# A change to a kernel

A Trainium2 kernel in Tile for eight cores. Each change is traced through the code before it is run; then its result is given, and at the end why.

## The inputs

From the reference program:

~~~python
kernel_name = 'mk_seq_preln_d2_jaxref_r8_3d6d4e'
~~~

The reference program's inputs, by name, type and shape, before any split over the cores:

~~~text
L0_attn_x: bfloat16 [1, 2048, 128]
L0_attn_w_qkv: bfloat16 [384, 128]
L0_attn_w_proj: bfloat16 [128, 128]
L0_attn_q_norm_w: bfloat16 [8]
L0_attn_k_norm_w: bfloat16 [8]
L0_ffn_w_freq_real: bfloat16 [128, 128]
L0_ffn_w_freq_imag: bfloat16 [128, 128]
L0_ffn_bias: bfloat16 [128]
L1_attn_Wq: bfloat16 [128, 128]
L1_attn_bq: bfloat16 [128]
L1_attn_Wk: bfloat16 [128, 128]
L1_attn_bk: bfloat16 [128]
L1_attn_Wv: bfloat16 [128, 128]
L1_attn_bv: bfloat16 [128]
L1_attn_Wo: bfloat16 [128, 128]
L1_attn_bo: bfloat16 [128]
L1_attn_stdp: bfloat16 [16]
L1_ffn_Wq: bfloat16 [128, 2560]
L1_ffn_Wkv: bfloat16 [128, 5120]
L1_ffn_Ws: bfloat16 [128, 40]
L1_ffn_Wd: bfloat16 [128, 40]
L1_ffn_Wo: bfloat16 [64, 640]
~~~

## The kernel

This version passes the check below. Parts that the changes do not touch are left out, as marked.

~~~python
import numpy as np
import ml_dtypes
import concourse.bass as bass
from concourse import mybir
from concourse.ap import AP
F32 = mybir.dt.float32
BF = mybir.dt.bfloat16
F16 = mybir.dt.float16
FR = mybir.dt.float32r
ALU = mybir.AluOpType
ACTF = mybir.ActivationFunctionType
AX = mybir.AxisListType
GROUPS = [list(range(8))]
NEG = -30000.0
LO_SUM = 1e-30
HI_SUM = 1e25
I32 = mybir.dt.int32
CORE = ("core_a", "core_b", "hbm")
def input_shard_spec():
    return {
        "L1_ffn_Wq": (None, CORE),
    }
def bc(ap, shape):
    return ap.to_broadcast(list(shape))
def fast_path(tc, nc, ins, out):
    V, S, G, T, SP = nc.vector, nc.scalar, nc.gpsimd, nc.tensor, nc.sync
    PE_ONLY = {mybir.EngineType.PE}
    S.preload_act_table_set("natural_log_exp_and_others")
    x = ins["L0_attn_x"]
    ident_np = np.eye(128, dtype=np.float32)
    maskT_np = np.where(np.arange(128)[:, None] > np.arange(128)[None, :], NEG, 0.0)
    keep_np = np.where(np.arange(128)[:, None] > np.arange(128)[None, :], 0.0, 1.0)
    cst_np = np.concatenate([ident_np, keep_np, maskT_np.T, maskT_np, np.ones((128, 2))], 1).astype(ml_dtypes.bfloat16)
    t = np.arange(2048, dtype=np.float32)
    fr = (32.0 ** (-np.arange(0, 8, 2, dtype=np.float32) / 8)).astype(np.float32)
    ang = (t[:, None] * fr[None]).astype(np.float32)
    c_, s_ = np.cos(ang), np.sin(ang)
    cs_np = np.concatenate([c_, c_, s_, s_], 1).astype(np.float32).reshape(16, 128, 16).transpose(1, 0, 2).copy()
    n = np.arange(128)
    th = 2 * np.pi * ((n[:, None] * n[None]) % 128) / 128
    blk = np.kron(np.eye(16), np.ones((8, 8)))
    c0_np = np.cos(th)
    c0_np[0, :] = 0.0
    dft_np = np.concatenate([np.cos(th), np.sin(th), blk, ident_np, c0_np, ident_np - 1.0 / 128], 1).astype(np.float32)
    perm_np = np.zeros((48, 112), np.float32)
    for g in range(4):
        for d in range(8):
            perm_np[g * 8 + d, g * 8 + d] = 1.0
            perm_np[g * 8 + d, 32 + g * 8 + d] = 1.0
            perm_np[g * 8 + (d + 4) % 8, 64 + g * 8 + d] = -1.0 if d < 4 else 1.0
    for d in range(16):
        perm_np[32 + d, 96 + d] = 1.0
# ... lines 53 to 57 left out
    fold_np = np.zeros((128, 18), np.float32)
    for m_ in range(4):
        for i_ in range(17):
            fold_np[32 * m_ + i_, 9 * (m_ // 2) + i_ % 9] = 1.0
    fold_d = nc.inline_tensor(fold_np, "k_fold")
    zero_d = nc.inline_tensor(np.zeros((64, 4096), ml_dtypes.bfloat16), "k_zero")
    with tc.sbuf_pool(name="cp", bufs=1) as cp, tc.sbuf_pool(name="wk", bufs=2) as wk:
        xs = cp.tile([128, 16, 128], BF, name="xs")
# ... lines 66 to 68 left out
        w3 = cp.tile([48, 128], BF, name="w3")
        cst = cp.tile([128, 514], BF, name="cst")
        perm = cp.tile([48, 112], F32, name="perm")
        cs_sb = cp.tile([128, 16, 16], F32, name="cs_sb")
        fold = cp.tile([128, 18], F32, name="fold")
        qkw = cp.tile([128, 2, 8], BF, name="qkw")
        wcol = cp.tile([48, 1], BF, name="wcol")
        wq3 = ins["L0_attn_w_qkv"].rearrange("(s r) d -> s r d", s=3)
        qn_, kn_ = ins["L0_attn_q_norm_w"], ins["L0_attn_k_norm_w"]
        S.dma_start(out=cst[:], in_=cst_d[:])
        S.dma_start(out=perm[:], in_=perm_d[:])
# ... lines 80 to 83 left out
        S.dma_start(out=xs[:, 4:8, :], in_=xv[:, 4:8, :])
        SP.dma_start(out=cs_sb[:], in_=cs_d[:])
        SP.dma_start(out=qkw[:, 0, :], in_=qn_.partition_broadcast(128))
        SP.dma_start(out=qkw[:, 1, :], in_=kn_.partition_broadcast(128))
        SP.dma_start(out=fold[:], in_=fold_d[:])
        for c in range(2, 4):
            S.dma_start(out=xs[:, 4 * c:4 * c + 4, :], in_=xv[:, 4 * c:4 * c + 4, :])
        dft = cp.tile([128, 768], F32, name="dft")
        SP.dma_start(out=dft[:], in_=dft_d[:])
        sq = {}
        for nm in ["L0_ffn_w_freq_real", "L0_ffn_w_freq_imag", "L0_attn_w_proj", "L1_attn_Wo"]:
            sq[nm] = cp.tile([128, 128], BF, name=nm)
            SP.dma_start(out=sq[nm][:], in_=ins[nm][:, :])
        kvqw = cp.tile([128, 3, 128], BF, name="kvqw")
        for i, nm in enumerate(["L1_attn_Wk", "L1_attn_Wv", "L1_attn_Wq"]):
            SP.dma_start(out=kvqw[:, i, :], in_=ins[nm][:, :])
        bia = cp.tile([128, 5, 128], BF, name="bia")
        for i, nm in enumerate(["L0_ffn_bias", "L1_attn_bk", "L1_attn_bv", "L1_attn_bq", "L1_attn_bo"]):
            SP.dma_start(out=bia[:, i, :], in_=ins[nm].partition_broadcast(128))
        stdb = cp.tile([128, 1], BF, name="stdb")
        std = ins["L1_attn_stdp"]
        SP.dma_start(out=stdb[:], in_=AP(std.tensor, 0, [[1, 16], [0, 8], [1, 1]]))
        xo = cp.tile([128, 2, 128], BF, name="xo")
        SP.dma_start(out=xo[:], in_=x[0][bass.ds(pid * 256, 256), :].rearrange("(a p) d -> p a d", a=2))
        wcf = cp.tile([128, 960], BF, name="wcf")
# ... lines 109 to 111 left out
        wgb = cp.tile([128, 80], BF, name="wgb")
        SP.dma_start(out=wgb[:, 0:40], in_=ins["L1_ffn_Wd"][:, :])
        SP.dma_start(out=wgb[:, 40:80], in_=ins["L1_ffn_Ws"][:, :])
        wos = cp.tile([128, 3, 128], BF, name="wos")
# ... lines 116 to 124 left out
        QT = cp.tile([128, 2048], F16, name="QT")
        KT = cp.tile([128, 2048], F16, name="KT")
        stg = cp.tile([128, 16, 4, 64], F16, name="stg")
        va = cp.tile([128, 784], FR, name="va")
        va4 = va[:, 96:640].rearrange("p (t h f) -> p t h f", t=16, h=2)
        onef = cp.tile([128, 784], F32, name="onef")
        mc = cp.tile([128, 128], F16, name="mc")
        oh2 = [cp.tile([128, 512], F32, name=f"oh{i}") for i in range(2)]
        V.memset(stg[:], 0.0)
        V.memset(stg[:, :, 2:4, 32:33], 1.0)
        KQ = cp.tile([128, 16, 2, 128], BF, name="KQ")
        SP.dma_start(out=KQ[64:128].rearrange("p t a f -> p (t a f)"), in_=zero_d[:])
        G.memset(onef[:], 1.0)
        G.tensor_copy(va[:], onef[:])
        G.memset(mc[:], 0.0)
        for i in range(2):
            G.memset(oh2[i][:], 0.0)
        ident16 = cp.tile([128, 128], F16, name="ident16")[:]
        V.tensor_copy(ident16, ident)
        epsc = cp.tile([128, 3], F32, name="epsc")
# ... lines 145 to 147 left out
        wpT = cp.tile([128, 128], F32, name="wpT")
        woT = cp.tile([128, 128], F32, name="woT")
        kvqT = cp.tile([128, 384], F32, name="kvqT")
        Mf = cp.tile([128, 128], F32, name="Mf")
        wg = cp.tile([128, 80], F32, name="wg")
        wgc = cp.tile([128, 80], F32, name="wgc")
        Os = cp.tile([128, 8, 16, 2], F32, name="Os")
        recs = cp.tile([128, 48], F32, name="recs")
        with tc.psum_pool(name="psA", bufs=1) as ps, tc.manual_schedule(engines=PE_ONLY):
            def xtile(dtype=F32):
                return ps.tile([128, 1024 if dtype == F32 else 2048], dtype, name="X", tag="X", bufs=2)
            def misc(dtype=F32):
                return ps.tile([128, 512 if dtype == F32 else 1024], dtype, name="Z", tag="A", bufs=4)
            zer = cp.tile([128, 272], BF, name="zer")
            G.memset(zer[:], 0.0)
            wm = cp.tile([48, 1], F32, name="wm")
            V.reduce_sum(wm[:], w3[:], axis=AX.X)
            V.tensor_scalar(wm[:], wm[:], 1.0 / 128, None, ALU.mult)
            wc = cp.tile([48, 128], F32, name="wc")
            V.tensor_scalar(wc[:], w3[:], wm[:], None, ALU.subtract)
            wcw = cp.tile([48, 128], F32, name="wcw")
            V.tensor_scalar(wcw[0:32, :], wc[0:32, :], wcol[0:32, :], None, ALU.mult)
            def weights_T():
                pw = misc()
                T.matmul(pw[:, 0:32], wc[:], perm[:, 0:32], start=True, stop=True)
                T.matmul(pw[:, 32:96], wcw[0:32, :], perm[0:32, 32:96], start=True, stop=True)
                T.matmul(pw[:, 96:112], wc[:], perm[:, 96:112], start=True, stop=True)
                V.tensor_copy(wcT[:, 0, :], pw[:, 0:112])
                V.tensor_tensor(wcT[:, 1, :], pw[:, 0:112], wcT[:, 0, :], ALU.subtract)
            wcT = cp.tile([128, 2, 112], F16, name="wcT")
            xT = cp.tile([128, 2048], BF, name="xT")
            ve = cp.tile([128, 16], F32, name="ve")
            rst = cp.tile([128, 16], F32, name="rst")
            def prep_x(c):
                pt = xtile(BF)
                for i in range(4):
                    T.transpose(pt[:, i * 128:(i + 1) * 128], xs[:, 4 * c + i, :], ident)
                S.copy(xT[:, c * 512:(c + 1) * 512], pt[:, 0:512])
                st = wk.tile([128, 4, 6], F32, name="st")
                mv = wk.tile([128, 4, 2], F32, name="mv")
                for i in range(4):
                    V.bn_stats(st[:, i, :], xs[:, 4 * c + i, :])
                    V.bn_aggr(mv[:, i, :], st[:, i, :])
                cv = ve[:, 4 * c:4 * c + 4]
                G.tensor_scalar(cv, mv[:, :, 1], 1e-5, None, ALU.add)
            def prep_z(c):
                cv = ve[:, 4 * c:4 * c + 4]
                z = misc()
                zv = z[:, 0:448].rearrange("p (t f) -> p t f", t=4)
                for i in range(4):
                    tok = xT[:, (4 * c + i) * 128:(4 * c + i + 1) * 128]
                    for k in range(2):
                        T.matmul(zv[:, i, :], tok, wcT[:, k, :], start=(k == 0), stop=(k == 1))
                sqv = wk.tile([128, 4, 32], F32, name="sqv")
                S.activation(sqv[:], zv[:, :, 0:32], ACTF.Square)
                ss = wk.tile([128, 4, 4], F32, name="ss")
                V.tensor_reduce(ss[:], sqv[:].rearrange("p t (g d) -> p t g d", d=8), AX.X, ALU.add)
                ee = wk.tile([128, 4], F32, name="ee")
                G.tensor_scalar(ee[:], cv, 1e-6, None, ALU.mult)
                uu = wk.tile([128, 5, 4], F32, name="uu")
                V.scalar_tensor_tensor(uu[:, 0:4, :], ss[:], 0.125, bc(ee[:].unsqueeze(2), [128, 4, 4]), ALU.mult, ALU.add)
                G.tensor_copy(uu[:, 4, :], cv)
                S.activation(uu[:], uu[:], ACTF.Ln)
                rr = wk.tile([128, 5, 4], F32, name="rr")
                S.activation(rr[:], uu[:], ACTF.Exp, scale=-0.5)
                m1 = wk.tile([128, 4, 4, 8], F32, name="m1")
                m2 = wk.tile([128, 4, 4, 8], F32, name="m2")
                csl = cs_sb[:, 4 * c:4 * c + 4, :].unsqueeze(2)
                V.tensor_tensor(m1[:], zv[:, :, 32:64].rearrange("p t (g d) -> p t g d", d=8),
                                bc(csl[:, :, :, 0:8], [128, 4, 4, 8]), ALU.mult)
                V.tensor_tensor(m2[:], zv[:, :, 64:96].rearrange("p t (g d) -> p t g d", d=8),
                                bc(csl[:, :, :, 8:16], [128, 4, 4, 8]), ALU.mult)
                V.tensor_tensor(m1[:], m1[:], m2[:], ALU.add)
                qn = wk.tile([128, 4, 4, 8], F32, name="qn")
                V.tensor_tensor(qn[:], m1[:], bc(rr[:, 0:4, :].unsqueeze(3), [128, 4, 4, 8]), ALU.mult)
                sg4 = stg[:, 4 * c:4 * c + 4]
                V.tensor_copy(sg4[:, :, :, 0:8], qn[:])
                V.tensor_tensor(sg4[:, :, :, 24:32], qn[:], sg4[:, :, :, 0:8], ALU.subtract)
                G.tensor_copy(sg4[:, :, 0:2, 16:24], sg4[:, :, 0:2, 0:8])
                G.tensor_copy(sg4[:, :, 2:4, 8:16], sg4[:, :, 2:4, 0:8])
                G.tensor_copy(sg4[:, :, 0:2, 8:16], sg4[:, :, 0:2, 24:32])
                G.tensor_copy(sg4[:, :, 2:4, 16:24], sg4[:, :, 2:4, 24:32])
                vf = wk.tile([128, 4, 2, 8], F32, name="vf")
                V.tensor_tensor(vf[:], zv[:, :, 96:112].rearrange("p t (h d) -> p t h d", h=2),
                                bc(rr[:, 4, :].unsqueeze(2).unsqueeze(3), [128, 4, 2, 8]), ALU.mult)
                G.tensor_copy(va4[:, 4 * c:4 * c + 4, :, 0:8], vf[:])
                G.tensor_tensor(va4[:, 4 * c:4 * c + 4, :, 9:17], vf[:], va4[:, 4 * c:4 * c + 4, :, 0:8], ALU.subtract)
            def prep_t(c):
                pt2 = xtile(F16)
                for i in range(4):
                    T.transpose(pt2[:, i * 128:(i + 1) * 128], stg[:, 4 * c + i, 0:2].rearrange("p g f -> p (g f)"), ident16)
                    T.transpose(pt2[:, 1024 + i * 128:1152 + i * 128], stg[:, 4 * c + i, 2:4].rearrange("p g f -> p (g f)"), ident16)
                cc = slice(c * 512, (c + 1) * 512)
                V.tensor_copy(QT[:, cc], pt2[:, 0:512])
                if c == 0:
                    S.copy(KT[:, cc], pt2[:, 1024:1536])
                else:
                    V.tensor_copy(KT[:, cc], pt2[:, 1024:1536])
# ... lines 246 to 248 left out
            qkm = cp.tile([128, 4], F32, name="qkm")
# ... lines 250 to 252 left out
            def warm(n):
                pw_ = xtile()
                for _ in range(n):
                    T.matmul(pw_[:, 0:384], ident, cst[:, 0:384], start=True, stop=True)
# ... lines 257 to 261 left out
            sg1 = cp.tile([128, 1], F32, name="sg1")
            wr = cp.tile([128, 3, 128], F32, name="wr")
            uv = cp.tile([128, 2, 128], F32, name="uv")
            kvqf = cp.tile([128, 3, 128], F32, name="kvqf")
            kvqm = cp.tile([128, 3], F32, name="kvqm")
            Cc, Sc, C0 = dft[:, 0:128], dft[:, 128:256], dft[:, 512:640]
            def side0():
                G.tensor_copy(wr[:, 0, :], sq["L0_ffn_w_freq_real"][:])
                G.tensor_copy(wr[:, 1, :], sq["L0_ffn_w_freq_imag"][:])
                G.tensor_scalar(wr[:, 2, :], wr[:, 0, :], -1.0, None, ALU.mult)
                G.tensor_copy(wg[:], wgb[:])
                G.tensor_copy(sg1[:], stdb[:])
                S.activation(sg1[:], sg1[:], ACTF.Exp, scale=-1.0)
                G.tensor_scalar(sg1[:], sg1[:], 1.0, None, ALU.add)
                V.reciprocal(sg1[:], sg1[:])
                V.tensor_reduce(kvqm[:], kvqw[:], AX.X, ALU.add)
                G.tensor_scalar(kvqm[:], kvqm[:], 1.0 / 128, None, ALU.mult)
                G.tensor_tensor(kvqf[:], kvqw[:], bc(kvqm[:].unsqueeze(2), [128, 3, 128]), ALU.subtract)
            def first_rows():
                pm0 = xtile()
                for h in range(2):
                    T.matmul(pm0[:, h * 512:h * 512 + 128], QT[64 * h:64 * h + 64, 0:128], KT[64 * h:64 * h + 64, 0:128], start=True, stop=True)
                for h in range(2):
                    T.matmul(pm0[:, h * 512:h * 512 + 128], ident, maskq, start=False, stop=True, skip_group_check=True)
                V.tensor_reduce(mc[:, 32:97:64], pm0[:].rearrange("p (h k) -> p h k", h=2)[:, :, 0:128], AX.X, ALU.max, negate=True)
                pt0 = misc(F16)
                T.transpose(pt0[:, 0:128], mc[:], ident16)
                V.tensor_copy(QT[32:33, 0:128], pt0[32:33, 0:128])
                V.tensor_copy(QT[96:97, 0:128], pt0[96:97, 0:128])
            accs_ = []
            def score(c, grp):
                p = xtile()
                W = 0
                for (j, off, q0, w) in grp:
                    for h in range(2):
                        hs = slice(64 * h, 64 * h + 64)
                        T.matmul(p[:, h * 512 + off:h * 512 + off + w], KT[hs, j * 128:(j + 1) * 128],
                                 QT[hs, c * 512 + q0:c * 512 + q0 + w], start=True, stop=True)
                    if j == 0 and c == 0:
                        for h in range(2):
                            T.matmul(p[:, h * 512:h * 512 + 128], ident, cst[:, 384:512], start=False, stop=True, skip_group_check=True)
                    W = max(W, off + w)
                P = wk.tile([128, 2, 512], FR, name="P", bufs=6)
                S.activation(P[:, :, 0:W], p[:].rearrange("p (h f) -> p h f", h=2)[:, :, 0:W], ACTF.Exp)
                for (j, off, q0, w) in grp:
                    if j >= 4 * c and j > 0:
                        V.scalar_tensor_tensor(P[:, :, off:off + 128], P[:, :, off:off + 128], 3e38,
                                               bc(keep.unsqueeze(1), [128, 2, 128]), ALU.min, ALU.mult)
                return P
            def values(c, grp, P):
                for (j, off, q0, w) in grp:
                    if j == 0:
                        accs_[:] = [ps.tile([128, 512], F32, name="acc", tag="A", bufs=4) for _ in range(4)]
                    for h in range(2):
                        for half in range(2):
                            m = 2 * h + half
                            ks = slice(64 * half, 64 * half + 64)
                            v0 = 96 + (2 * j + h) * 17 - 32 * m
                            T.matmul(accs_[m][:, q0:q0 + w], va[ks, v0:v0 + 128], P[ks, h, off:off + w],
                                     start=(j == 0), stop=True, skip_group_check=True)
            def gather_heads(c):
                oh = oh2[c % 2]
                for m in range(4):
                    rs = slice(32 * m, 32 * m + 17)
                    if c == 3 and m % 2:
                        S.copy(oh[rs, :], accs_[m][rs, :])
                    else:
                        V.tensor_copy(oh[rs, :], accs_[m][rs, :])
                def fold_mm():
                    po = xtile()
                    pov = po[:, 0:72].rearrange("p (t h f) -> p t h f", t=4, h=2)
                    for t_ in range(4):
                        T.matmul(po[:, t_ * 18:t_ * 18 + 18], oh[:, t_ * 128:(t_ + 1) * 128], fold[:], start=True, stop=True)
                    rv = recs[:, 8 * c:8 * c + 8].rearrange("p (t h f) -> p t h f", t=4, h=2)
                    V.reciprocal(rv, pov[:, :, :, 8:9])
                    for a in range(2):
                        V.tensor_tensor(Os[:, 2 * c:2 * c + 2, :, a].rearrange("p s (h d) -> p s h d", h=2),
                                        pov[:, a::2, :, 0:8], bc(rv[:, a::2], [128, 2, 2, 8]), ALU.mult)
                return fold_mm
            seq = []
            for c in range(4):
                gl = [[(j, 0, 0, 512)] for j in range(4 * c + 1)]
                gl.append([(4 * c + 1, 0, 128, 384), (4 * c + 3, 384, 384, 128)])
                gl.append([(4 * c + 2, 0, 256, 256)])
                for k, grp in enumerate(gl):
                    seq.append((c, grp, k == len(gl) - 1))
            hooks = {2: [lambda: prep_t(1)], 5: [lambda: prep_t(2)], 11: [lambda: prep_t(3)]}
            prep_t(0)
            first_rows()
            prep_z(2)
            prep_z(3)
            side0()
            pend, folds = [], []
            hold = [0]
            def retire():
                c, grp, last, P = pend.pop(0)
                values(c, grp, P)
                if last:
                    folds.append([3, gather_heads(c)])
                    hold[0] = 2
            for k, (c, grp, last) in enumerate(seq):
                for f in hooks.pop(k, []):
                    f()
                pend.append((c, grp, last, score(c, grp)))
                if hold[0]:
                    hold[0] -= 1
                else:
                    for _ in range(2):
                        if len(pend) > 2 and not hold[0]:
                            retire()
                for f in folds:
                    f[0] -= 1
                while folds and folds[0][0] <= 0:
                    folds.pop(0)[1]()
            while pend:
                retire()
            for f in folds:
                f[1]()
        with tc.psum_pool(name="psR", bufs=1) as ps, tc.manual_schedule(engines=PE_ONLY):
            def atile(dtype=F32):
                return ps.tile([128, 512 if dtype == F32 else 1024], dtype, name="A", tag="A", bufs=6)
            def warm(src, n):
                pw_ = ps.tile([128, 512], F32, name="W", tag="W", bufs=1)
                for _ in range(n):
                    T.matmul(pw_[:, 0:128], identf, src, start=True, stop=True)
            OR0 = cp.tile([128, 8, 32], F32, name="OR0")
            with tc.collective(replica_groups=GROUPS, shared_outs=[OR0[:]], sems=1) as cc:
                nn = cc.remote_dma_broadcast_einops(OR0[:], Os[:].rearrange("p s f a -> p (s f a)"), remote_sem=cc.sems[0], rearrange="R p (S f) -> S p R f")
                cc.wait_inc(cc.sems[0], nn, acquire=[OR0[:]])
            def tr_w(dst, src, scale=None):
                pt = atile(BF if src.dtype == BF else F32)
                T.transpose(pt[:, 0:128], src, ident if src.dtype == BF else identf)
                if scale is None:
                    S.copy(dst, pt[:, 0:128])
                else:
                    S.activation(dst, pt[:, 0:128], ACTF.Copy, scale=scale)
            def side1():
                pu = atile()
                T.matmul(pu[:, 0:128], wr[:, 0, :], C0, start=True, stop=False)
                T.matmul(pu[:, 0:128], wr[:, 1, :], Sc, start=False, stop=True)
                T.matmul(pu[:, 128:256], wr[:, 1, :], C0, start=True, stop=False)
                T.matmul(pu[:, 128:256], wr[:, 2, :], Sc, start=False, stop=True)
                S.copy(uv[:, 0, :], pu[:, 0:128])
                S.activation(uv[:, 1, :], pu[:, 128:256], ACTF.Copy, scale=-1.0)
            def side2():
                pm = atile()
                T.matmul(pm[:, 0:128], uv[:, 0, :], Cc, start=True, stop=False)
                T.matmul(pm[:, 0:128], uv[:, 1, :], Sc, start=False, stop=True)
                S.activation(Mf[:], pm[:, 0:128], ACTF.Copy, scale=1.0 / 128)
            def side3():
                pg = atile()
                T.matmul(pg[:, 0:80], dft[:, 640:768], wg[:], start=True, stop=True)
                S.copy(wgc[:], pg[:, 0:80])
            sides = [lambda: tr_w(wpT[:], sq["L0_attn_w_proj"][:]), side1, side3, side2,
                     lambda: tr_w(kvqT[:, 0:128], kvqf[:, 0, :]),
# ... lines 417 to 422 left out
            def stats(src):
                st = wk.tile([128, 2, 6], F32, name="lst")
                mv = wk.tile([128, 2, 2], F32, name="lmv")
                rs = wk.tile([128, 2], F32, name="lrs", bufs=4)
                for a in range(2):
                    V.bn_stats(st[:, a, :], src[:, a, :])
                    V.bn_aggr(mv[:, a, :], st[:, a, :])
                S.activation(rs[:], mv[:, :, 1], ACTF.Ln, bias=epsc[:, 0:1])
                S.activation(rs[:], rs[:], ACTF.Exp, scale=-0.5)
                return mv, rs
            def rowsT(src, nm, dst=None):
                pt = atile()
                for a in range(2):
                    T.transpose(pt[:, a * 128:(a + 1) * 128], src[:, a, :], identf)
                xT_ = cp.tile([128, 256], F32, name=nm)
                S.copy(xT_[:], pt[:, 0:256])
                return xT_
# ... lines 440 to 445 left out
            oT = cp.tile([128, 256], F32, name="oT")
# ... lines 447 to 449 left out
            x1 = cp.tile([128, 2, 128], F32, name="x1")
# ... lines 451 to 454 left out
            x1b = cp.tile([128, 2, 128], F32, name="x1b")
            G.tensor_tensor(x1b[:], x1[:], bc(bia[:, 0:1, :], [128, 2, 128]), ALU.add)
            pa = atile()
            x2 = cp.tile([128, 2, 128], F32, name="x2")
# ... lines 459 to 466 left out
            x2b = cp.tile([128, 2, 128], F32, name="x2b")
# ... lines 468 to 474 left out
            kvu = cp.tile([128, 2, 257], F32, name="kvu")
# ... lines 476 to 479 left out
            ke = cp.tile([128, 2, 128], F32, name="ke")
            S.activation(ke[:], kvu[:, :, 0:128], ACTF.Exp)
            kr = cp.tile([128, 2, 128], F32, name="kr")
            V.tensor_scalar(kr[:], kvu[:, :, 0:128], 0.0, None, ALU.max)
            kk = cp.tile([128, 2, 128], F32, name="kk")
# ... lines 485 to 488 left out
            kvm = cp.tile([128, 128], F32, name="kvm")
            V.tensor_tensor(kvm[:], pkk[:, 0:128], blkm, ALU.mult)
            kvs = cp.tile([128, 9], F32, name="kvs")
            S.copy(kvs[:, 8:9], pkk[:, 128:129])
            V.tensor_reduce(kvs[:, 0:8], kvm[:].rearrange("p (h v) -> p v h", v=8), AX.X, ALU.add)
            kvr = cp.tile([128, 8, 9], F32, name="kvr")
# ... lines 495 to 497 left out
            qu = cp.tile([128, 2, 128], F32, name="qu")
            for a in range(2):
                V.scalar_tensor_tensor(qu[:, a, :], pq[:, a * 128:(a + 1) * 128], r2[:, a:a + 1], bia[:, 3, :], ALU.mult, ALU.add)
            qe = cp.tile([128, 2, 128], F32, name="qe")
            S.activation(qe[:], qu[:], ACTF.Exp)
            qr = cp.tile([128, 2, 128], F32, name="qr")
            V.tensor_scalar(qr[:], qu[:], 0.0, None, ALU.max)
            q2r = cp.tile([128, 2, 128], F32, name="q2r")
# ... lines 506 to 508 left out
            kva = cp.tile([128, 9], F32, name="kva")
            V.tensor_reduce(kva[:], kvr[:].rearrange("p r f -> p f r"), AX.X, ALU.add)
            kvb = cp.tile([128, 2, 128], F32, name="kvb")
# ... lines 512 to 518 left out
            dd = cp.tile([128, 256], F32, name="dd")
            S.activation(dd[:], pd[:, 0:256], ACTF.Ln, bias=epsc[:, 1:2])
            S.activation(dd[:], dd[:], ACTF.Exp, scale=-1.0)
            aT = cp.tile([128, 256], F32, name="aT")
# ... lines 523 to 526 left out
            x3 = cp.tile([128, 2, 128], F32, name="x3")
# ... lines 528 to 531 left out
            xh = cp.tile([128, 2, 128], BF, name="xh")
# ... lines 533 to 537 left out
            h3b = cp.tile([128, 256], BF, name="h3b")
            V.tensor_copy(h3b[:], pt[:, 0:256])
            XT = cp.tile([128, 8, 256], BF, name="XT")
# ... lines 541 to 545 left out
            sg = cp.tile([128, 32, 5], F32, name="sg")
            sgf = sg[:].rearrange("p g e -> p (g e)")
            nr3 = cp.tile([128, 2], F32, name="nr3")
# ... lines 549 to 555 left out
            win = cp.tile([128, 32, 5], F32, name="win")
            for e in range(5):
                G.memset(win[:, :, e:e + 1], float(e))
            for d in range(1, 5):
                cmp_ = wk.tile([128, 32, 4], F32, name="cmp")
# ... lines 561 to 564 left out
            gs = cp.tile([128, 8, 2, 15], F32, name="gs")
            md = cp.tile([128, 2, 8, 5], BF, name="md")
# ... lines 567 to 572 left out
            GT = cp.tile([128, 8, 30], F32, name="GT")
# ... lines 574 to 577 left out
        W3 = cp.tile([128, 16, 194], BF, name="W3")
        G.memset(W3[:, :, 192:194], 1.0)
        xfin = out[0].rearrange("(r a p) d -> p r a d", r=8, a=2)
        with tc.psum_pool(name="psD", bufs=1) as ps:
            def misc(dtype=F32):
                return ps.tile([128, 512 if dtype == F32 else 1024], dtype, name="Z", tag="Z", bufs=1)
            def prep1(n, tt):
                G5 = wk.tile([128, 15, 64], BF, name="G5", bufs=3)
                for half, ns in ((0, 8), (1, 7)):
                    p = ps.tile([128, 512], F32, name="PJ", tag="PJ", bufs=2)
# ... lines 588 to 591 left out
                t1 = wk.tile([128, 3, 2, 64], BF, name="t1", bufs=3)
                V.tensor_tensor(t1[:], g3[:, :, 0:2, :], g3[:, :, 2:4, :], ALU.add)
                t2 = wk.tile([128, 3, 64], BF, name="t2", bufs=3)
                G.tensor_tensor(t2[:], t1[:, :, 0, :], t1[:, :, 1, :], ALU.add)
                G.tensor_tensor(W3[:, tt, 0:192].rearrange("p (g d) -> p g d", g=3), t2[:], g3[:, :, 4, :], ALU.add)
            def prep2(n, tt):
                o = misc(BF)
                T.transpose(o[:, 0:128], W3[:, tt, 0:128], ident)
                S.copy(KQ[0:64, tt, 0, :], o[0:64, 0:128])
                S.copy(KQ[0:64, tt, 1, :], o[64:128, 0:128])
            accs = {}
            cnt = {}
            def e1(qc, j, st):
                hf, qq = qc // 2, qc % 2
                p = ps.tile([128, 512], F32, name="X", tag="X", bufs=3)
                tq = 8 * qq + hf
                T.matmul(p[:].rearrange("p (a f) -> p a f", a=4), KQ[:, j, 0, :], KQ[:, tq:tq + 7:2, 1, :], start=True, stop=True)
                st["P"] = wk.tile([128, 512], BF, name="PD", bufs=5)
                S.activation(st["P"][:], p[:], ACTF.Exp, scale=0.125)
            oS = [cp.tile([128, 8, 66], BF, name=f"oS{i}") for i in range(2)]
            G.memset(oS[0][:, :, 64:66], 1.0)
            ok = cp.tile([128, 2, 48], F32, name="ok")
            okm = cp.tile([128, 1], F32, name="okm")
            bad = cp.tile([1, 1], I32, name="bad")
            def e2(qc, j, st):
                hf, qq = qc // 2, qc % 2
                if qc not in accs:
                    accs[qc] = ps.tile([128, 4, 65], F32, name="acc", tag="acc", bufs=2)
# ... lines 620 to 631 left out
            def owner(hf):
# ... lines 633 to 637 left out
                OR = cp.tile([128, 8, 66], BF, name=f"OR{hf}")
# ... lines 639 to 641 left out
                om = cp.tile([128, 8, 6, 64], BF, name=f"om{hf}")
# ... lines 643 to 646 left out
                def fin1():
# ... lines 648 to 651 left out
                    omT = cp.tile([128, 3, 128], BF, name=f"omT{hf}")
                    V.tensor_copy(omT[:].rearrange("p b t -> p (b t)"), pt[:, 0:384])
                    def fin2():
# ... lines 655 to 657 left out
                        xf = cp.tile([128, 128], BF, name=f"xf{hf}")
                        V.tensor_tensor(xf[:], py[:, 0:128], x3[:, hf, :], ALU.add)
                        XF = cp.tile([128, 8, 128], BF, name=f"XF{hf}")
# ... lines 661 to 664 left out
                        if hf == 1:
                            okr = cp.tile([128, 2], BF, name="okr")
# ... lines 667 to 678 left out
            def emit_e():
                qc, j = queue.pop(0)
                st = {}
                e1(qc, j, st)
                clock[0] += 0.48
                pend.append((qc, j, st))
                drain(2)
                while later and later[0][0] <= clock[0]:
                    f = later.pop(0)[1]()
                    if f is not None:
                        later.append((clock[0] + 4.0, f))
            def drain(keep):
                while len(pend) > keep:
                    f = e2(*pend.pop(0))
                    if f is not None:
                        later.append((clock[0] + 1.0, f))
# ... lines 695 to 722 left out
def true_max_path(tc, nc, ins, out):
    V, S, G, T, SP = nc.vector, nc.scalar, nc.gpsimd, nc.tensor, nc.sync
# ... lines 725 to 742 left out
    with tc.sbuf_pool(name="cp", bufs=1) as cp, tc.sbuf_pool(name="wk", bufs=2) as wk, \
            tc.psum_pool(name="ps", bufs=2) as ps:
        def ptile(dtype=F32):
            return ps.tile([128, 1536 if dtype == F32 else 3072], dtype, name="S", tag="S", bufs=2)
        def atile(dtype=F32):
            return ps.tile([128, 512 if dtype == F32 else 1024], dtype, name="A", tag="A", bufs=2)
        xs = cp.tile([128, 16, 128], BF, name="xs")
        xv = x[0].rearrange("(t p) d -> p t d", p=128)
        w3 = cp.tile([48, 128], BF, name="w3")
        cst = cp.tile([128, 384], BF, name="cst")
        SP.dma_start(out=xs[:, 0:4, :], in_=xv[:, 0:4, :])
        S.dma_start(out=cst[:], in_=cst_d[:])
# ... lines 755 to 757 left out
        cs_sb = cp.tile([128, 16, 8], F32, name="cs_sb")
        S.dma_start(out=cs_sb[:], in_=cs_d[:])
        qkw = cp.tile([128, 2, 8], BF, name="qkw")
        S.dma_start(out=qkw[:, 0, :], in_=ins["L0_attn_q_norm_w"].partition_broadcast(128))
        S.dma_start(out=qkw[:, 1, :], in_=ins["L0_attn_k_norm_w"].partition_broadcast(128))
        for c in range(1, 4):
            SP.dma_start(out=xs[:, 4 * c:4 * c + 4, :], in_=xv[:, 4 * c:4 * c + 4, :])
        dft = cp.tile([128, 384], F32, name="dft")
        SP.dma_start(out=dft[:], in_=dft_d[:])
        sq = {}
        for nm in ["L0_attn_w_proj", "L0_ffn_w_freq_real", "L0_ffn_w_freq_imag", "L1_attn_Wq", "L1_attn_Wk", "L1_attn_Wv", "L1_attn_Wo"]:
            sq[nm] = cp.tile([128, 128], BF, name=nm)
            SP.dma_start(out=sq[nm][:], in_=ins[nm][:, :])
        bia = cp.tile([128, 4, 128], BF, name="bia")
        for i, nm in enumerate(["L0_ffn_bias", "L1_attn_bk", "L1_attn_bv", "L1_attn_bo"]):
            SP.dma_start(out=bia[:, i, :], in_=ins[nm].partition_broadcast(128))
        bqs = cp.tile([128, 2], BF, name="bqs")
# ... lines 775 to 777 left out
        xo = cp.tile([128, 2, 128], BF, name="xo")
        SP.dma_start(out=xo[:], in_=x[0][bass.ds(pid * 256, 256), :].rearrange("(p a) d -> p a d", a=2))
        wcat = cp.tile([128, 3, 320], BF, name="wcat")
# ... lines 781 to 783 left out
        wgb = cp.tile([128, 80], BF, name="wgb")
        SP.dma_start(out=wgb[:, 0:40], in_=ins["L1_ffn_Wd"][:, :])
        SP.dma_start(out=wgb[:, 40:80], in_=ins["L1_ffn_Ws"][:, :])
        wg = cp.tile([128, 80], F32, name="wg")
        G.tensor_copy(wg[:], wgb[:])
        wos = cp.tile([128, 3, 128], BF, name="wos")
# ... lines 790 to 794 left out
        ident16 = cp.tile([128, 128], F16, name="ident16")[:]
        G.tensor_copy(ident16, ident)
        identf = cp.tile([128, 128], F32, name="identf")[:]
# ... lines 798 to 800 left out
        ones = cp.tile([128, 128], BF, name="ones")
        G.memset(ones[:], 1.0)
        QT = cp.tile([128, 2048], F16, name="QT")
        KT = [cp.tile([128, 2048], F16, name=f"KT{h}") for h in range(2)]
        stg = cp.tile([128, 16, 128], F16, name="stg")
        va = cp.tile([128, 16, 2, 20], BF, name="va")
# ... lines 807 to 810 left out
        def evac_transpose(dst, src, w=128):
            dt = src.dtype
            pt = atile(dt)
            T.transpose(pt[0:dst.shape[0], 0:w], src, (ident16 if dt == F16 else ident)[0:src.shape[0], 0:src.shape[0]])
            V.tensor_copy(dst, pt[0:dst.shape[0], 0:w])
        wm = cp.tile([48, 1], F32, name="wm")
        V.reduce_sum(wm[:], w3[:], axis=AX.X)
        V.tensor_scalar(wm[:], wm[:], 1.0 / 128, None, ALU.mult)
        wc = cp.tile([48, 128], F32, name="wc")
        V.tensor_scalar(wc[:], w3[:], wm[:], None, ALU.subtract)
        wch = cp.tile([48, 2, 128], F16, name="wch")
        V.tensor_copy(wch[:, 0, :], wc[:])
        V.tensor_tensor(wch[:, 1, :], wc[:], wch[:, 0, :], ALU.subtract)
        wcT = cp.tile([128, 2, 48], F16, name="wcT")
        for i in range(2):
            evac_transpose(wcT[:, i, :], wch[:, i, :], 48)
        TA = cp.tile([128, 16, 4, 8], F32, name="TA")
        TB = cp.tile([128, 16, 4, 8], F32, name="TB")
        wsc = cp.tile([128, 2, 8], F32, name="wsc")
        wng = cp.tile([128, 2, 8], F32, name="wng")
# ... lines 831 to 842 left out
        xT = cp.tile([128, 2048], BF, name="xT")
        ve = cp.tile([128, 16], F32, name="ve")
        rst = cp.tile([128, 16], F32, name="rst")
        for c in range(4):
# ... lines 847 to 856 left out
            st = wk.tile([128, 4, 6], F32, name="st")
            mv = wk.tile([128, 4, 2], F32, name="mv")
# ... lines 859 to 863 left out
            lnv = wk.tile([128, 4], F32, name="lnv")
            S.activation(lnv[:], cv, ACTF.Ln)
            S.activation(rst[:, 4 * c:4 * c + 4], lnv[:], ACTF.Exp, scale=-0.5)
            sqv = wk.tile([128, 4, 32], F32, name="sqv")
            S.activation(sqv[:], zv[:, :, 0:32], ACTF.Square)
            ss = wk.tile([128, 4, 4], F32, name="ss")
            V.tensor_reduce(ss[:], sqv[:].rearrange("p t (g d) -> p t g d", d=8), AX.X, ALU.add)
            ee = wk.tile([128, 4], F32, name="ee")
            V.tensor_scalar(ee[:], cv, 1e-6, None, ALU.mult)
            uu = wk.tile([128, 4, 4], F32, name="uu")
            V.scalar_tensor_tensor(uu[:], ss[:], 0.125, bc(ee[:].unsqueeze(2), [128, 4, 4]), ALU.mult, ALU.add)
            S.activation(uu[:], uu[:], ACTF.Ln)
            rr = wk.tile([128, 4, 4], F32, name="rr")
            S.activation(rr[:], uu[:], ACTF.Exp, scale=-0.5)
            qn = wk.tile([128, 4, 4, 8], F32, name="qn")
            V.tensor_tensor(qn[:], zv[:, :, 0:32].rearrange("p t (g d) -> p t g d", d=8),
                            bc(rr[:].unsqueeze(3), [128, 4, 4, 8]), ALU.mult)
            m1 = wk.tile([128, 4, 4, 8], F32, name="m1")
            m2 = wk.tile([128, 4, 4, 8], F32, name="m2")
# ... lines 883 to 888 left out
            lo = wk.tile([128, 4, 4, 8], F16, name="lo")
# ... lines 890 to 894 left out
            vf = wk.tile([128, 4, 2, 8], F32, name="vf")
# ... lines 896 to 907 left out
        for nm in ["L0_attn_w_proj", "L1_attn_Wq", "L1_attn_Wo"]:
            wT[nm] = cp.tile([128, 128], F32, name="t" + nm)
        wkvT = cp.tile([128, 256], F32, name="wkvT")
# ... lines 911 to 914 left out
        sgm = cp.tile([128, 2], F32, name="sgm")
        V.tensor_copy(sgm[:], bqs[:])
        sg1 = cp.tile([128, 1], F32, name="sg1")
# ... lines 918 to 923 left out
        wr = cp.tile([128, 3, 128], F32, name="wr")
# ... lines 925 to 928 left out
        uv = cp.tile([128, 2, 128], F32, name="uv")
# ... lines 930 to 939 left out
        Mf = cp.tile([128, 128], F32, name="Mf")
        V.tensor_scalar(Mf[:], pm[:, 0:128], 1.0 / 128, None, ALU.mult)
        ndA = [cp.tile([128, 16, 128], BF, name=f"ndA{h}") for h in range(2)]
        OT = cp.tile([16, 2048], F32, name="OT")
        def rowmax_diag(nd, nparts, pieces, scr):
            m = scr.tile([128, 4], F32, name="mx")
            for i, (kw, emit) in enumerate(pieces):
                p = ptile()
                emit(p)
                V.tensor_reduce(m[:, i:i + 1], p[:, 0:kw], AX.X, ALU.max)
            if len(pieces) > 1:
                V.tensor_reduce(m[:, 3:4], m[:, 0:len(pieces)], AX.X, ALU.max)
                mm = m[:, 3:4]
            else:
                mm = m[:, 0:1]
            V.tensor_scalar(nd, ident, mm, -1.0, ALU.mult, ALU.mult)
        for c in range(4):
# ... lines 957 to 963 left out
                        def emit(p, k0=k0, k1=k1, qsl=qsl, h=h, nk=nk):
                            for kk in range(k0, k1, 512):
                                ke = min(kk + 512, k1)
                                last = ke == nk
                                T.matmul(p[:, kk - k0:ke - k0], qsl, KT[h][:, kk:ke], start=True, stop=True)
                                if last:
                                    T.matmul(p[:, ke - 128 - k0:ke - k0], ident, maskq, start=False, stop=True, skip_group_check=True)
# ... lines 971 to 983 left out
            for g0 in range(0, len(banks), 3):
# ... lines 985 to 994 left out
                P = wk.tile([128, 1536], F16, name="P", bufs=3)
                W = 512 * len(grp)
# ... lines 997 to 1004 left out
            rec = wk.tile([128, 2, 4, 1], F32, name="rec")
            V.reciprocal(rec[:], av[:, :, :, 8:9])
            O = wk.tile([128, 4, 2, 8], F32, name="O")
            O2 = wk.tile([128, 4, 2, 8], F32, name="O2")
# ... lines 1009 to 1015 left out
        OTall = cp.tile([128, 256], F32, name="OTall")
# ... lines 1017 to 1019 left out
        def layernorm_T(src, nm):
            st = wk.tile([128, 2, 6], F32, name="lst")
            mv = wk.tile([128, 2, 2], F32, name="lmv")
# ... lines 1023 to 1025 left out
            rs = wk.tile([128, 2], F32, name="lrs")
# ... lines 1027 to 1029 left out
            xh = wk.tile([128, 2, 128], F32, name="lxh")
# ... lines 1031 to 1035 left out
            xhT = cp.tile([128, 256], F32, name=nm)
# ... lines 1037 to 1041 left out
        x1 = cp.tile([128, 2, 128], F32, name="x1")
        V.tensor_tensor(x1[:], pa[:, 0:256].rearrange("p (a d) -> p a d", a=2), xo[:], ALU.add)
        x1b = cp.tile([128, 2, 128], F32, name="x1b")
# ... lines 1045 to 1049 left out
        x2 = cp.tile([128, 2, 128], F32, name="x2")
        V.tensor_tensor(x2[:], pa[:, 0:256].rearrange("p (a d) -> p a d", a=2), x1b[:], ALU.add)
        x2b = cp.tile([128, 2, 128], F32, name="x2b")
# ... lines 1053 to 1060 left out
        ku = cp.tile([128, 2, 128], F32, name="ku")
        V.tensor_tensor(ku[:], pkvv[:, :, 0:128], bc(bia[:, 1:2, :], [128, 2, 128]), ALU.add)
        ke = cp.tile([128, 2, 128], F32, name="ke")
        V.tensor_scalar(ke[:], ku[:], 0.0, None, ALU.min)
        S.activation(ke[:], ke[:], ACTF.Exp)
        kk = cp.tile([128, 2, 128], F32, name="kk")
        V.scalar_tensor_tensor(kk[:], ku[:], 0.0, ke[:], ALU.max, ALU.add)
        vv = cp.tile([128, 2, 129], F32, name="vv")
# ... lines 1069 to 1074 left out
        kvm = cp.tile([128, 128], F32, name="kvm")
        V.tensor_tensor(kvm[:], pkk[:, 0:128], blkm, ALU.mult)
        kvs = cp.tile([128, 9], F32, name="kvs")
        V.tensor_reduce(kvs[:, 0:8], kvm[:].rearrange("p (h v) -> p v h", v=8), AX.X, ALU.add)
        V.tensor_copy(kvs[:, 8:9], pkk[:, 128:129])
        kvr = cp.tile([128, 8, 9], F32, name="kvr")
# ... lines 1081 to 1083 left out
        qe = cp.tile([128, 256], F32, name="qe")
        V.tensor_scalar(qe[:], pq[:, 0:256], sgm[:, 0:1], 0.0, ALU.add, ALU.min)
        S.activation(qe[:], qe[:], ACTF.Exp)
        qr = cp.tile([128, 256], F32, name="qr")
        V.tensor_scalar(qr[:], pq[:, 0:256], sgm[:, 0:1], 0.0, ALU.add, ALU.max)
        q2 = cp.tile([128, 256], F32, name="q2")
        V.tensor_tensor(q2[:], qr[:], qe[:], ALU.add)
        kva = cp.tile([128, 9], F32, name="kva")
        V.tensor_reduce(kva[:], kvr[:].rearrange("p r f -> p f r"), AX.X, ALU.add)
        kvb = cp.tile([128, 2, 128], F32, name="kvb")
# ... lines 1094 to 1099 left out
        dd = cp.tile([128, 256], F32, name="dd")
        V.tensor_scalar(dd[:], pn[:, 256:512], 1e-6, None, ALU.add)
        V.reciprocal(dd[:], dd[:])
        aT = cp.tile([128, 256], F32, name="aT")
# ... lines 1104 to 1107 left out
        x3 = cp.tile([128, 2, 128], F32, name="x3")
        V.tensor_tensor(x3[:], pa[:, 0:256].rearrange("p (a d) -> p a d", a=2), x2b[:], ALU.add)
        h3 = layernorm_T(x3, "h3")
        h3b = cp.tile([128, 256], BF, name="h3b")
        S.copy(h3b[:], h3[:])
        XT = cp.tile([128, 8, 256], BF, name="XT")
# ... lines 1114 to 1121 left out
        sg = cp.tile([128, 32, 5], F32, name="sg")
# ... lines 1123 to 1125 left out
        win = cp.tile([128, 32, 5], F32, name="win")
        for e in range(5):
            G.memset(win[:, :, e:e + 1], float(e))
        for d in range(1, 5):
            cmp_ = wk.tile([128, 32, 4], F32, name="cmp")
# ... lines 1131 to 1134 left out
        gs = cp.tile([128, 8, 2, 3, 5], F32, name="gs")
# ... lines 1136 to 1141 left out
        GT = cp.tile([128, 8, 30], F32, name="GT")
# ... lines 1143 to 1146 left out
        KD = cp.tile([128, 2048], BF, name="KD")
        QD = cp.tile([128, 2048], BF, name="QD")
        vD = cp.tile([128, 16, 66], BF, name="vD")
        G.memset(vD[:, :, 64:66], 1.0)
        G5s = [cp.tile([128, 17, 64], BF, name=f"G5_{i}") for i in range(2)]
# ... lines 1152 to 1171 left out
        ndD = cp.tile([128, 16, 128], BF, name="ndD")
        YP = cp.tile([128, 16, 128], BF, name="YP")
        oms = [cp.tile([128, 4, 6, 64], BF, name=f"om{i}") for i in range(2)]
        for i in range(2):
            G.memset(oms[i][:], 0.0)
        for c in range(4):
# ... lines 1178 to 1181 left out
                    def emit(p, k0=k0, k1=k1, qsl=qsl):
                        for kk_ in range(k0, k1, 512):
                            T.matmul(p[:, kk_ - k0:kk_ - k0 + 512], qsl, KD[:, kk_:kk_ + 512], start=True, stop=True)
# ... lines 1185 to 1189 left out
            for g0 in range(0, 16, 3):
# ... lines 1191 to 1196 left out
                P = wk.tile([128, 1536], BF, name="P", bufs=3)
                W = 512 * len(js)
# ... lines 1199 to 1204 left out
            rec = wk.tile([128, 4, 1], F32, name="recd")
            V.reciprocal(rec[:], av[:, :, 64:65])
            md = wk.tile([128, 4, 5], F32, name="md")
# ... lines 1208 to 1211 left out
            for a in range(4):
# ... lines 1213 to 1215 left out
                omT = wk.tile([128, 3, 128], BF, name="omT")
# ... lines 1217 to 1221 left out
        YR = cp.tile([128, 8, 256], BF, name="YR")
# ... lines 1223 to 1225 left out
        py = atile()
        for r in range(8):
            T.matmul(py[:, 0:256], ident, YR[:, r, :], start=(r == 0), stop=(r == 7))
        xf = cp.tile([128, 256], BF, name="xf")
        V.tensor_tensor(xf[:], py[:, 0:256], x3[:].rearrange("p a d -> p (a d)"), ALU.add)
        XF = cp.tile([128, 8, 256], BF, name="XF")
# ... lines 1232 to 1235 left out
def kernel(tc, ins, outs):
    nc = tc.nc
    ins = {k: v[:] for k, v in ins.items()}
    flag = fast_path(tc, nc, ins, outs[0])
    with tc.If(flag > 0):
        true_max_path(tc, nc, ins, outs[0])
~~~

## The check

Each version is built for the chip and then run in the instruction-level simulator with its race detector on. The run must end, and the outputs must be finite and agree with the reference within bounds. A version can fail by a data race, a semaphore race, a deadlock, NaN or inf, wrong values, a read of memory that it has not written, or a refusal by the build. The simulator fills memory that was never written with NaN and refuses most reads of bytes that still belong to an earlier tile. Tile gives a tile its slot at its first write; tiles of one tag take their slots in the order in which the code first writes them, while other ready work may be reordered; a deadlock over slots is found when the kernel is built.

## Change 1, to the kernel above

~~~diff
--- before.py
+++ after.py
@@ -55,10 +55,10 @@
     cs_d = nc.inline_tensor(cs_np, "k_cs")
     dft_d = nc.inline_tensor(dft_np, "k_dft")
     perm_d = nc.inline_tensor(perm_np, "k_perm")
-    fold_np = np.zeros((128, 18), np.float32)
-    for m_ in range(4):
+    fold_np = np.zeros((81, 18), np.float32)
+    for h_ in range(2):
         for i_ in range(17):
-            fold_np[32 * m_ + i_, 9 * (m_ // 2) + i_ % 9] = 1.0
+            fold_np[64 * h_ + i_, 9 * h_ + i_ % 9] = 1.0
     fold_d = nc.inline_tensor(fold_np, "k_fold")
     zero_d = nc.inline_tensor(np.zeros((64, 4096), ml_dtypes.bfloat16), "k_zero")
     with tc.sbuf_pool(name="cp", bufs=1) as cp, tc.sbuf_pool(name="wk", bufs=2) as wk:
@@ -70,7 +70,7 @@
         cst = cp.tile([128, 514], BF, name="cst")
         perm = cp.tile([48, 112], F32, name="perm")
         cs_sb = cp.tile([128, 16, 16], F32, name="cs_sb")
-        fold = cp.tile([128, 18], F32, name="fold")
+        fold = cp.tile([81, 18], F32, name="fold")
         qkw = cp.tile([128, 2, 8], BF, name="qkw")
         wcol = cp.tile([48, 1], BF, name="wcol")
         wq3 = ins["L0_attn_w_qkv"].rearrange("(s r) d -> s r d", s=3)
@@ -125,20 +125,17 @@
         QT = cp.tile([128, 2048], F16, name="QT")
         KT = cp.tile([128, 2048], F16, name="KT")
         stg = cp.tile([128, 16, 4, 64], F16, name="stg")
-        va = cp.tile([128, 784], FR, name="va")
-        va4 = va[:, 96:640].rearrange("p (t h f) -> p t h f", t=16, h=2)
-        onef = cp.tile([128, 784], F32, name="onef")
+        va = cp.tile([128, 4096], FR, name="va")
+        va4 = va[:].rearrange("p (t h f) -> p t h f", t=16, h=2)
         mc = cp.tile([128, 128], F16, name="mc")
-        oh2 = [cp.tile([128, 512], F32, name=f"oh{i}") for i in range(2)]
+        oh2 = [cp.tile([81, 512], F32, name=f"oh{i}") for i in range(2)]
+        G.memset(va[:], 0.0)
+        G.memset(va4[:, :, :, 8:9], 1.0)
         V.memset(stg[:], 0.0)
         V.memset(stg[:, :, 2:4, 32:33], 1.0)
         KQ = cp.tile([128, 16, 2, 128], BF, name="KQ")
         SP.dma_start(out=KQ[64:128].rearrange("p t a f -> p (t a f)"), in_=zero_d[:])
-        G.memset(onef[:], 1.0)
-        G.tensor_copy(va[:], onef[:])
         G.memset(mc[:], 0.0)
-        for i in range(2):
-            G.memset(oh2[i][:], 0.0)
         ident16 = cp.tile([128, 128], F16, name="ident16")[:]
         V.tensor_copy(ident16, ident)
         epsc = cp.tile([128, 3], F32, name="epsc")
@@ -157,7 +154,9 @@
             def xtile(dtype=F32):
                 return ps.tile([128, 1024 if dtype == F32 else 2048], dtype, name="X", tag="X", bufs=2)
             def misc(dtype=F32):
-                return ps.tile([128, 512 if dtype == F32 else 1024], dtype, name="Z", tag="A", bufs=4)
+                turn[0] += 1
+                return ps.tile([128, 512 if dtype == F32 else 1024], dtype, name="Z", tag=f"acc{turn[0] % 4}", bufs=1)
+            turn = [3]
             zer = cp.tile([128, 272], BF, name="zer")
             G.memset(zer[:], 0.0)
             wm = cp.tile([48, 1], F32, name="wm")
@@ -311,33 +310,32 @@
             def values(c, grp, P):
                 for (j, off, q0, w) in grp:
                     if j == 0:
-                        accs_[:] = [ps.tile([128, 512], F32, name="acc", tag="A", bufs=4) for _ in range(4)]
+                        accs_[:] = [ps.tile([128, 512], F32, name="acc", tag=f"acc{2 * (c % 2) + k}", bufs=1) for k in range(2)]
                     for h in range(2):
                         for half in range(2):
-                            m = 2 * h + half
                             ks = slice(64 * half, 64 * half + 64)
-                            v0 = 96 + (2 * j + h) * 17 - 32 * m
-                            T.matmul(accs_[m][:, q0:q0 + w], va[ks, v0:v0 + 128], P[ks, h, off:off + w],
-                                     start=(j == 0), stop=True, skip_group_check=True)
+                            v0 = (2 * j + h) * 128 - 64 * h
+                            T.matmul(accs_[half][:, q0:q0 + w], va[ks, v0:v0 + 128], P[ks, h, off:off + w],
+                                     start=(j == 0 and h == 0), stop=True, skip_group_check=True)
             def gather_heads(c):
                 oh = oh2[c % 2]
-                for m in range(4):
-                    rs = slice(32 * m, 32 * m + 17)
-                    if c == 3 and m % 2:
-                        S.copy(oh[rs, :], accs_[m][rs, :])
-                    else:
-                        V.tensor_copy(oh[rs, :], accs_[m][rs, :])
-                def fold_mm():
-                    po = xtile()
-                    pov = po[:, 0:72].rearrange("p (t h f) -> p t h f", t=4, h=2)
-                    for t_ in range(4):
+                V.tensor_copy(oh[:], accs_[0][0:81, :])
+                V.tensor_tensor(oh[:], oh[:], accs_[1][0:81, :], ALU.add)
+                st = {}
+                def part(k):
+                    if k == 0:
+                        st["po"] = ps.tile([128, 512], F32, name="po", tag=f"acc{2 * (c % 2)}", bufs=1)
+                    po = st["po"]
+                    for t_ in (2 * k, 2 * k + 1):
                         T.matmul(po[:, t_ * 18:t_ * 18 + 18], oh[:, t_ * 128:(t_ + 1) * 128], fold[:], start=True, stop=True)
-                    rv = recs[:, 8 * c:8 * c + 8].rearrange("p (t h f) -> p t h f", t=4, h=2)
-                    V.reciprocal(rv, pov[:, :, :, 8:9])
-                    for a in range(2):
-                        V.tensor_tensor(Os[:, 2 * c:2 * c + 2, :, a].rearrange("p s (h d) -> p s h d", h=2),
-                                        pov[:, a::2, :, 0:8], bc(rv[:, a::2], [128, 2, 2, 8]), ALU.mult)
-                return fold_mm
+                    if k == 1:
+                        pov = po[:, 0:72].rearrange("p (t h f) -> p t h f", t=4, h=2)
+                        rv = recs[:, 8 * c:8 * c + 8].rearrange("p (t h f) -> p t h f", t=4, h=2)
+                        V.reciprocal(rv, pov[:, :, :, 8:9])
+                        for a in range(2):
+                            V.tensor_tensor(Os[:, 2 * c:2 * c + 2, :, a].rearrange("p s (h d) -> p s h d", h=2),
+                                            pov[:, a::2, :, 0:8], bc(rv[:, a::2], [128, 2, 2, 8]), ALU.mult)
+                return [lambda: part(0), lambda: part(1)]
             seq = []
             for c in range(4):
                 gl = [[(j, 0, 0, 512)] for j in range(4 * c + 1)]
@@ -352,23 +350,19 @@
             prep_z(3)
             side0()
             pend, folds = [], []
-            hold = [0]
             def retire():
                 c, grp, last, P = pend.pop(0)
                 values(c, grp, P)
                 if last:
-                    folds.append([3, gather_heads(c)])
-                    hold[0] = 2
+                    f = gather_heads(c)
+                    folds.append([3, f[0]])
+                    folds.append([4, f[1]])
             for k, (c, grp, last) in enumerate(seq):
                 for f in hooks.pop(k, []):
                     f()
                 pend.append((c, grp, last, score(c, grp)))
-                if hold[0]:
-                    hold[0] -= 1
-                else:
-                    for _ in range(2):
-                        if len(pend) > 2 and not hold[0]:
-                            retire()
+                if len(pend) > 2:
+                    retire()
                 for f in folds:
                     f[0] -= 1
                 while folds and folds[0][0] <= 0:
~~~

### Trace

1. The hunks, in order.
 - `fold_np` becomes (81, 18), with ones at `[64 * h_ + i_, 9 * h_ + i_ % 9]`. The tile `fold` becomes [81, 18].
 - `va` grows from [128, 784] to [128, 4096] FR and `va4` views all of it. `onef` and its copy go, and two `G.memset` calls write `va`. `oh2` shrinks to 81 partitions and loses its memset.
 - `misc` takes tags `acc0` to `acc3` in turn, bufs=1, in place of tag `A` with bufs=4.
 - `values` uses two accumulators, one per key half, with a new `v0` and a new start flag.
 - `gather_heads` copies and adds, then returns two `part` closures. `po` moves from tag X to an acc tag.
 - `retire` and the main loop lose `hold`. One retirement per trip remains.

2. Fold matrix. For h=0, i=0..8 reaches columns 0..8 and i=9..16 reaches columns 0..7. For h=1, rows 64..80 reach columns 9..17. The last row is 80, so 81 rows suffice. `fold[:]` and `oh[:, ...]` both have 81 contraction partitions. The DMA `SP.dma_start(out=fold[:], in_=fold_d[:])` has equal shapes.

3. Layout of `va`. 16 × 2 × 128 = 4096, so each (t, h) block has 128 columns. `vf` goes to 0:8, the one to 8, and the remainder to 9:17; columns 17..127 stay zero. `v0 = (2 * j + h) * 128 - 64 * h`:
 - j=0, h=0: window 0..127. Output rows 0..16 carry head 0, the rest zero.
 - j=0, h=1: window 64..191. Rows 0..63 are zeros from block 0; row 64 is column 128, so rows 64..80 carry head 1.
 - j=7, h=1: v0 = 15·128 − 64 = 1856, and column 1920 lands on row 64.
 - j=15, h=1: v0 = 3904, ending at 4032, inside 4096.
 The negative shift never leaves the tile, because it occurs only with h=1.

4. Who writes `va` before the matmul reads it? `G.memset(va[:], 0.0)` covers every column, `G.memset(va4[:, :, :, 8:9], 1.0)` the ones, and `prep_z` the values. The ones and the values each overlap the full memset, and the matmuls read them, so Tile orders both after that memset and each matmul after the writes to the columns that it reads. Columns of blocks not yet prepared are not read early: trip c reads j up to 4c+3, which `prep_z(c)` fills.

5. Legality of the memset. `va` is FR, and the passing code filled `onef` in F32 and converted it by `G.tensor_copy(va[:], onef[:])`. Does a memset straight to float32r build? SBUF is legal memory for GpSimd, the element is 4 bytes and aligned, and 0.0 and 1.0 are exact in any rounding. The Trainium skill does not say that memset refuses this dtype. The detour through `onef` in the passing code suggests some reason for it, and no printed line gives one. This remains the open risk of the change.

6. Accumulation flags. For j=0 the group is `(0, 0, 0, 512)`, the full bank. Per half, h=0 has start=True and writes all 128 partitions and 512 columns; h=1 has start=False and adds. Is anything lost by the missing second start? No: the Trainium skill's PSUM page says a matmul without the first flag adds where the bit is set, and h=0 set every column. Later j's write subsets (c=0: 128..511 and 384..511, then 256..511) and add.

7. Row tiles. half=0 uses partitions 0..63 and half=1 uses 64..127. `accs_[half]` keeps each row tile in its own bank, so the collision between row tiles that the Trainium skill describes on its PSUM page does not arise. Both heads of one half share the row tile and follow each other.

8. Zeros times P. Previously unused rows were discarded; now head 0's rows receive 0 × P of head 1. An infinity in P would give NaN across heads. Diagonal blocks are limited by `ALU.min` with 3e38 and `keep`; the c=0, j=0 block has its mask added before Exp. Off-diagonal P enters its own head's sum either way, so infinity there already spoiled that sum. Ordinary values stay finite.

9. Gathering. `V.tensor_copy(oh[:], accs_[0][0:81, :])`, then an add with `oh` in SBUF and `accs_[1]` in PSUM: one PSUM input, as the Trainium skill's PSUM page allows. All 81 rows are written by the matmuls, including zero rows 17..63, so the dropped `oh2` memset leaves nothing unwritten.

10. PSUM space. X: [128, 1024] F32 is two banks, bufs=2 gives four. `acc0` to `acc3` give four. Eight banks in all. A F16 `misc` of 1024 elements is also 2 KiB.

11. Turn counter. `turn = [3]` stands right after the function and before the printed calls to the functions that use it. The first call gives 4 % 4 = 0. Each `misc` result is read by V or S and then released; nothing holds one into the loop. Left-out lines 257 to 261 may alter the count, which only changes which tag is used.

12. Slot order over the loop. Trip lengths are 3, 7, 11, 15, so last groups sit at k=2, 9, 20, 35. Trip k retires item k−2.
 - c=0 starts at k=2 on acc0/acc1. Its last retires at k=4; counters 3 and 4 become 2 and 3 in that trip, so `part(0)` runs at k=6 and `part(1)` at k=7.
 - c=1 starts at k=5 on acc2/acc3, retires at 11, and folds at 13 and 14 on acc2.
 - c=2 starts at k=12 on acc0/acc1, after c=0's `po` at 6 and 7. It retires at 22 and folds at 24 and 25.
 - c=3 starts at k=23 on acc2/acc3, after c=1's `po` at 13 and 14. Its last two items retire in `while pend`, and `f[1]()` runs both parts in order.
 Can `po` wait on something behind it on PE? It needs acc0 free, which depends on the V copy of finished sums. No cycle forms.

13. `accs_[:] = [...]` at k=5 replaces the list after `gather_heads(0)` at k=4 has emitted its reads. The parts keep `oh` and `st["po"]` only. `oh2[c % 2]` is rewritten by c=2 at k=22, after c=0's matmuls at 6 and 7.

14. `po` reads. Four matmuls fill columns 0..71, each with start=True on disjoint columns, complete in themselves. The reciprocal and products read only 0..71 after the fourth. `Os` and `recs` keep their indices.

15. Removal of `hold`. It delayed retirements only and carried no wait. `pend` reaches three, below P's six buffers. SBUF growth is about 10 KB per partition from `va` less `onef`; the total cannot be formed from the printed lines.

16. Weighing. Indices, flags, banks, tag order and folding all close. The riskiest new access is `G.memset(va[:], 0.0)` on float32r: its data are closed by the full-tile write, while its acceptance by the build is not settled by any printed line. The forecast is a pass, with a build refusal as the main alternative.

Verdict before the run: it passes the check (chance of passing: 57 in 100).

### Result

The version was refused by the build.

~~~text
AssertionError: memset: ap has dtype dt.float32r, which MEMSET cannot write (the compiler back end fails NEFF generation with NCC_IXCG864, an ISA check); memset a float32 bitcast of the access pattern instead, ap.bitcast(dt.float32), which fills it with the constant's float32 bits (a float32r matmul truncates the low 12 mantissa bits of whatever the tile holds)
~~~

## Trying a fix

Step 5 names it: `G.memset(va[:], 0.0)` is the MEMSET to `dt.float32r` that the message refuses, and `G.memset(va4[:, :, :, 8:9], 1.0)` repeats the slip. Both need a float32 view. The words of 0.0 and 1.0 have zero low 12 mantissa bits, so truncation changes nothing.

~~~diff
--- before.py
+++ after.py
@@ -130,6 +130,6 @@
         mc = cp.tile([128, 128], F16, name="mc")
         oh2 = [cp.tile([81, 512], F32, name=f"oh{i}") for i in range(2)]
-        G.memset(va[:], 0.0)
-        G.memset(va4[:, :, :, 8:9], 1.0)
+        G.memset(va[:].bitcast(F32), 0.0)
+        G.memset(va4[:, :, :, 8:9].bitcast(F32), 1.0)
         V.memset(stg[:], 0.0)
         V.memset(stg[:, :, 2:4, 32:33], 1.0)
~~~

The two memsets now write F32 through views of the same bytes, as the message advises, and the matmuls still read `va` as FR. Element size and strides stay, so the views fit. What may have been hidden is an SBUF overflow, since `va` less `onef` adds about 10 KB per partition, or a fault in the new tags. Banks and tag order close in the trace, so a pass is likelier. Chance of passing: 82 in 100.

The patched version passed the check.

The pass confirms that the build accepts both float32 views and that the enlarged `va`, the two accumulators and the new tags run together in the check. It cures the fault for the check, adds no ordering and gives up no part of the change. The patched version was not run on a chip. The two edited lines ran only together, so neither is proven alone, and no other printed memset targets a float32r tile.

## Why change 1 failed

MEMSET may not take an access pattern of dtype float32r as its output; the rule comes from the message. Before the change no memset touched `va`. `G.memset(onef[:], 1.0)` filled an F32 tile, `G.tensor_copy(va[:], onef[:])` converted it, and the values came from `prep_z`. The change removed that detour while `va` stayed FR.

On a chip. The build refuses this version, so no program exists and nothing reaches a chip.

The trace in hindsight. Step 5 reached the right lines and left the question open. It said that the detour through `onef` "suggests some reason for it", but its reasons for acceptance were memory, alignment and exact values, none of which decides which dtypes the instruction may write. Step 16 still forecast a pass. The printed code gave evidence: `va` is FR, it was filled by copies and arithmetic, and every memset printed in the passing code targets an F32, BF or F16 tile.

Step 12's counts hold. A part appended with 3 during trip 4 falls to 2 in trip 4, 1 in trip 5 and 0 in trip 6, and the one appended with 4 reaches 0 in trip 7. With 36 trips, the last two items of c=3 do retire in `while pend`.

Step 15's growth is right: 16384 bytes, less 3136 for the old `va` and 3136 for `onef`, is 10112 bytes. The patched version passed, so this growth fits, although the left-out lines hide the total.

To carry over. Check the dtype of the access pattern that each memset writes, also where the values are exact: the message shows that memset may not write float32r, while a float32 bitcast of the same bytes is accepted.
